# Reworked tail of the banded-attention pipeline: last two units finished on the vector engine, last unit split into halves

A Trainium2 kernel in raw Bass, reviewed for correctness before it was run.

## The reference

~~~python
import numpy as np
import jax
import jax.numpy as jnp
def _softmax(x, axis=-1):
    return jax.nn.softmax(x, axis=axis)
def _gelu(x):
    return jax.nn.gelu(x, approximate=True)
def _silu(x):
    return jax.nn.silu(x)
def _sigmoid(x):
    return jax.nn.sigmoid(x)
def _layernorm(x, axis=-1, eps=1e-05):
    m = jnp.mean(x, axis=axis, keepdims=True)
    v = jnp.var(x, axis=axis, keepdims=True)
    return (x - m) / jnp.sqrt(v + eps)
def _scatter_add(tgt, idx, src, axis=0):
    return tgt.at[idx].add(src)
def _segment_sum(src, seg, n):
    return jax.ops.segment_sum(src, seg, n)
kernel_name = 'mk_prb_d1_jaxref_r8_5249ec'
def setup_inputs(seed: int=0):
    np.random.seed(seed)
    _w = jnp.asarray
    def _L0_attn_setup():
        import jax, jax.numpy as jnp
        import numpy as np
        N_EMBD = 128
        BLOCK_SIZE = 256
        ATTN_SPAN = 32
        LN_EPS = 1e-05
        def _band_mask(T, span, dtype):
            ones = jnp.ones((T, T), dtype=dtype)
            return jnp.tril(ones, 0) * (1.0 - jnp.tril(ones, -span))
        def _layer_norm(h, w, b):
            mu = jnp.mean(h, axis=-1, keepdims=True)
            var = jnp.var(h, axis=-1, keepdims=True)
            return (h - mu) * jax.lax.rsqrt(var + LN_EPS) * w + b
        key = jax.random.key(seed)
        k_x, k_w, k_b, k_lw = jax.random.split(key, 4)
        B, T, C = (4, BLOCK_SIZE, N_EMBD)
        x = jax.random.normal(k_x, (B, T, C), dtype=jnp.float32)
        lim = 1.0 / np.sqrt(C)
        W_qkv = jax.random.uniform(k_w, (C, 3 * C), minval=-lim, maxval=lim, dtype=jnp.float32)
        b_qkv = jax.random.uniform(k_b, (3 * C,), minval=-lim, maxval=lim, dtype=jnp.float32)
        ln_w = jnp.ones((C,), dtype=jnp.float32)
        ln_b = jnp.zeros((C,), dtype=jnp.float32)
        return {'x': x, 'W_qkv': W_qkv, 'b_qkv': b_qkv, 'ln_w': ln_w, 'ln_b': ln_b}
    _L0_attn_in = _L0_attn_setup()
    def _L0_ffn_setup():
        import jax, jax.numpy as jnp
        import numpy as np
        INT4_QMAX = 7.0
        def simulate_quantize_int4(w):
            scale = jnp.max(jnp.abs(w)) / INT4_QMAX
            q = jnp.clip(jnp.round(w / scale), -8.0, 7.0)
            return q * scale
        key = jax.random.key(seed)
        k_x, k_w, k_bias, k_a, k_b = jax.random.split(key, 5)
        d_in, features, rank = (128, 128, 16)
        x = jax.random.normal(k_x, (4, 1024, d_in), dtype=jnp.float32)
        kernel = jax.random.normal(k_w, (d_in, features), dtype=jnp.float32)
        bias = jax.random.normal(k_bias, (features,), dtype=jnp.float32)
        a = jax.random.normal(k_a, (d_in, rank), dtype=jnp.float32) * (1.0 / np.sqrt(d_in))
        b = jax.random.normal(k_b, (rank, features), dtype=jnp.float32) * 0.01
        return {'x': x, 'kernel': kernel, 'bias': bias, 'a': a, 'b': b}
    _L0_ffn_in = _L0_ffn_setup()
    _d = {'L0_attn_x': _L0_attn_in['x'], 'L0_attn_W_qkv': _L0_attn_in['W_qkv'], 'L0_attn_b_qkv': _L0_attn_in['b_qkv'], 'L0_attn_ln_w': _L0_attn_in['ln_w'], 'L0_attn_ln_b': _L0_attn_in['ln_b'], 'L0_ffn_kernel': _L0_ffn_in['kernel'], 'L0_ffn_bias': _L0_ffn_in['bias'], 'L0_ffn_a': _L0_ffn_in['a'], 'L0_ffn_b': _L0_ffn_in['b']}
    _x0 = _d['L0_attn_x']
    _d['L0_attn_x'] = jax.random.normal(jax.random.fold_in(jax.random.key(seed), 1), (4, 1024, 128), dtype=_x0.dtype)
    del _x0
    return _d
def reference(L0_attn_x, L0_attn_W_qkv, L0_attn_b_qkv, L0_attn_ln_w, L0_attn_ln_b, L0_ffn_kernel, L0_ffn_bias, L0_ffn_a, L0_ffn_b):
    def _L0_attn_ref(x, W_qkv, b_qkv, ln_w, ln_b):
        import jax, jax.numpy as jnp
        import numpy as np
        N_EMBD = 128
        BLOCK_SIZE = 256
        ATTN_SPAN = 32
        LN_EPS = 1e-05
        def _band_mask(T, span, dtype):
            ones = jnp.ones((T, T), dtype=dtype)
            return jnp.tril(ones, 0) * (1.0 - jnp.tril(ones, -span))
        def _layer_norm(h, w, b):
            mu = jnp.mean(h, axis=-1, keepdims=True)
            var = jnp.var(h, axis=-1, keepdims=True)
            return (h - mu) * jax.lax.rsqrt(var + LN_EPS) * w + b
        B, T, C = x.shape
        qkv = x @ W_qkv + b_qkv
        q, k, v = jnp.split(qkv, 3, axis=-1)
        scale = np.sqrt(C * ATTN_SPAN).astype(np.float32)
        scores = jnp.einsum('bid,bjd->bij', q, k) / scale
        scores = scores * _band_mask(T, ATTN_SPAN, x.dtype)[None, :, :]
        out = jnp.einsum('bij,bjd->bid', scores, v)
        return _layer_norm(out, ln_w, ln_b)
    def _L0_ffn_ref(x, kernel, bias, a, b):
        import jax, jax.numpy as jnp
        import numpy as np
        INT4_QMAX = 7.0
        def simulate_quantize_int4(w):
            scale = jnp.max(jnp.abs(w)) / INT4_QMAX
            q = jnp.clip(jnp.round(w / scale), -8.0, 7.0)
            return q * scale
        w = simulate_quantize_int4(kernel)
        y = jnp.einsum('bsd,df->bsf', x, w) + bias
        lora = jnp.einsum('bsr,rf->bsf', jnp.einsum('bsd,dr->bsr', x, a), b)
        return y + lora
    x = L0_attn_x
    xn = _layernorm(x, axis=-1)
    x = x + _L0_attn_ref(xn, L0_attn_W_qkv, L0_attn_b_qkv, L0_attn_ln_w, L0_attn_ln_b) + _L0_ffn_ref(xn, L0_ffn_kernel, L0_ffn_bias, L0_ffn_a, L0_ffn_b)
    return x
_drawn_inputs = setup_inputs
def setup_inputs(seed=0):
    import zlib
    import numpy as np
    out = dict(_drawn_inputs(seed))
    spreads = {'L0_attn_ln_w': (1.0, 0.6), 'L0_attn_ln_b': (0.0, 0.8)}
    factors = {'L0_attn_b_qkv': 4.042, 'L0_ffn_a': 8.0, 'L0_ffn_b': 8.0}
    for name, (base, spread) in spreads.items():
        noise = np.random.default_rng([zlib.crc32(name.encode()), seed]).standard_normal(out[name].shape)
        drawn = base * np.exp(spread * noise) if base else spread * noise
        out[name] = jnp.asarray(drawn.astype(out[name].dtype))
    for name, factor in factors.items():
        out[name] = (out[name] * factor).astype(out[name].dtype)
    return out
~~~

## The kernel before

This version passed the check below.

~~~python
import concourse.bass as bass
from concourse import mybir
from contextlib import ExitStack
F32 = mybir.dt.float32
I32 = mybir.dt.int32
ALU = mybir.AluOpType
ACT = mybir.ActivationFunctionType
AX = mybir.AxisListType
def band_block_kernel(nc, x, w_qkv, b_qkv, ln_w, ln_b, w_ffn, bias_ffn, lora_a, lora_b, out):
    C = 128
    B, T, _ = x.shape
    TILES = 4
    UTOK = TILES * C
    HALFU = TILES // 2
    HEAD = 3
    UNITS = T // UTOK
    SPAN = 32
    REACH = C + SPAN
    HALF = C // 2
    RANK = lora_a.shape[1]
    EPS = 1e-5
    SCORE_SCALE = 1.0 / float(C * SPAN) ** 0.5
    QMAX = 7.0
    ROUND = 12582912.0
    TOP12 = -4096
    WARM = (10, 0, 0)
    assert UNITS == 2 and x.shape[2] == C
    x_v = x.rearrange("b (u k p) c -> b u p k c", u=UNITS, p=C)
    out_v = out.rearrange("b (u k p) c -> b u p k c", u=UNITS, p=C)
    with ExitStack() as ctx:
        def sb(name, shape, dt=F32):
            return ctx.enter_context(nc.sbuf_tensor(name, shape, dt))
        def pb(name, shape=(128, 512)):
            return ctx.enter_context(nc.psum_tensor(name, list(shape), F32))
        def sem(name):
            return ctx.enter_context(nc.semaphore(name))
        wqkv_sb = sb("wqkv_sb", [C, 3 * C])
        bqkv_row = sb("bqkv_row", [1, 3 * C])
        bias_rows = sb("bias_rows", [2, C])
        wf_raw = sb("wf_raw", [C, C])
        a_sb = sb("a_sb", [C, RANK])
        b_sb = sb("b_sb", [RANK, C])
        lnw_b = sb("lnw_b", [C, C])
        ident = sb("ident", [C, C])
        centre = sb("centre", [C, C])
        ones = sb("ones", [C, C])
        inv_rows = sb("inv_rows", [2, C])
        mask = sb("mask", [C, REACH])
        minus_half = sb("minus_half", [C, TILES])
        eps_col = sb("eps_col", [C, TILES])
        qkvT = sb("qkvT", [C, 3 * C])
        warm_out = sb("warm_out", [C, 1])
        g_sb = sb("g_sb", [C, C])
        wv_sb = sb("wv_sb", [C, C])
        aT_sb = sb("aT_sb", [RANK, C])
        wf_sb = sb("wf_sb", [C, C])
        small = sb("small", [C, 12])
        amax, gmax, q0, e7a, e7, scale, rscale, nrscale, sc_hi, sc_lo = (small[:, n:n + 1] for n in range(10))
        dmax = sb("dmax", [C, C])
        quo = sb("quo", [C, C])
        quo_hi = sb("quo_hi", [C, C])
        quo_lo = sb("quo_lo", [C, C])
        res = sb("res", [C, 4, C])
        quo2 = sb("quo2", [C, C])
        qint = sb("qint", [C, C])
        qclip = sb("qclip", [C, C])
        wq4 = sb("wq4", [C, C])
        x_sb = sb("x_sb", [C, B * UNITS * TILES, C])
        stats = [sb(f"stats{h}", [C, TILES, 6]) for h in range(2)]
        meanvar = [sb(f"meanvar{h}", [C, TILES, 2]) for h in range(2)]
        vareps = [sb(f"vareps{h}", [C, TILES]) for h in range(2)]
        rstd = [sb(f"rstd{h}", [C, TILES]) for h in range(2)]
        mr = [sb(f"mr{h}", [C, TILES]) for h in range(2)]
        shift = [sb(f"shift{h}", [C, TILES]) for h in range(2)]
        xt = [sb(f"xt{h}", [C, TILES, C]) for h in range(2)]
        xt_carry = sb("xt_carry", [C, C])
        xtT = [sb(f"xtT{h}", [C, UTOK]) for h in range(2)]
        zT = [sb(f"zT{h}", [C, UTOK]) for h in range(2)]
        sm = [sb(f"sm{h}", [C, TILES, REACH]) for h in range(2)]
        sxT = [sb(f"sxT{h}", [C, UTOK]) for h in range(2)]
        sq_junk = sb("sq_junk", [C, TILES, C])
        ssq = [sb(f"ssq{h}", [C, TILES]) for h in range(2)]
        vareps2 = [sb(f"vareps2{h}", [C, TILES]) for h in range(2)]
        rstd2 = [sb(f"rstd2{h}", [C, TILES]) for h in range(2)]
        att = [sb(f"att{h}", [C, TILES, C]) for h in range(2)]
        xy = [sb(f"xy{h}", [C, TILES, C]) for h in range(2)]
        res_out = [sb(f"res_out{h}", [C, TILES, C]) for h in range(2)]
        w_ps = pb("w_ps")
        xT_ps = pb("xT_ps")
        z_ps = pb("z_ps")
        s_ps = [pb(f"s_ps{n}") for n in range(2)]
        sx_ps = pb("sx_ps")
        o_ps = [pb("o_ps"), w_ps]
        y_ps = pb("y_ps")
        wqkv_in, bqkv_in, biasf_in, lnb_in, wf_in, a_in, b_in, lnw_in = (
            sem(n) for n in ("wqkv_in", "bqkv_in", "biasf_in", "lnb_in", "wf_in", "a_in", "b_in", "lnw_in"))
        x_first_in = sem("x_first_in")
        x_in = [sem(f"x_in{h}") for h in range(2)]
        stored = [sem(f"stored{h}") for h in range(2)]
        ones_set = sem("ones_set")
        ident_set = sem("ident_set")
        centre_set = sem("centre_set")
        mask_set = sem("mask_set")
        pool_chain = sem("pool_chain")
        s_ps_zeroed = sem("s_ps_zeroed")
        qkvT_done = sem("qkvT_done")
        qkvT_ready = sem("qkvT_ready")
        aT_done = sem("aT_done")
        aT_ready = sem("aT_ready")
        g_done = sem("g_done")
        g_ready = sem("g_ready")
        wv_done = sem("wv_done")
        wv_ready = sem("wv_ready")
        dmax_ready = sem("dmax_ready")
        gmax_done = sem("gmax_done")
        dve_chain = sem("dve_chain")
        wq4_ready = sem("wq4_ready")
        wf_done = sem("wf_done")
        wf_ready = sem("wf_ready")
        bn_done = sem("bn_done")
        stats_ready = sem("stats_ready")
        vareps_chain = sem("vareps_chain")
        rstd_ready = sem("rstd_ready")
        shift_chain = sem("shift_chain")
        shift_ready = sem("shift_ready")
        xt_head_ready = sem("xt_head_ready")
        xt_tail_ready = sem("xt_tail_ready")
        carry_ready = sem("carry_ready")
        xT_done = sem("xT_done")
        xtT_ready = sem("xtT_ready")
        z_done = sem("z_done")
        zT_ready = sem("zT_ready")
        s_done = sem("s_done")
        sm_ready = sem("sm_ready")
        sx_done = sem("sx_done")
        sxT_ready = sem("sxT_ready")
        o_done = sem("o_done")
        ssq_ready = sem("ssq_ready")
        rstd2_chain = sem("rstd2_chain")
        rstd2_ready = sem("rstd2_ready")
        att_ready = sem("att_ready")
        y_done = sem("y_done")
        xy_ready = sem("xy_ready")
        res_ready = [sem(f"res_ready{h}") for h in range(2)]
        def unit_of_x(i, h, k, count=1):
            first = (2 * i + h) * TILES + k
            if isinstance(first, int):
                return x_sb[:, first:first + count, :]
            return x_sb[:, bass.ds(first, count), :]
        block = ctx.enter_context(nc.Block())
        @block.sync
        def _(sp):
            for h in range(UNITS):
                sp.sem_inc(stored[h], 16)
            sp.dma_start(x_sb[:, 0:HALFU, :], x_v[0, 0, :, 0:HALFU, :]).then_inc(x_first_in, 16)
            sp.dma_start(x_sb[:, HALFU:TILES, :], x_v[0, 0, :, HALFU:TILES, :]).then_inc(x_in[0], 16)
            sp.dma_start(bqkv_row[:, :], b_qkv.rearrange("(a n) -> a n", a=1)).then_inc(bqkv_in, 16)
            sp.dma_start(x_sb[:, TILES:2 * TILES, :], x_v[0, 1]).then_inc(x_in[1], 16)
            sp.dma_start(a_sb[:, :], lora_a).then_inc(a_in, 16)
            sp.wait_ge(x_in[0], 16)
            sp.dma_start(x_sb[:, 2 * TILES:3 * TILES, :], x_v[1, 0]).then_inc(x_in[0], 16)
            sp.dma_start(b_sb[:, :], lora_b).then_inc(b_in, 16)
            sp.dma_start(bias_rows[0:1, :], bias_ffn.rearrange("(a n) -> a n", a=1)).then_inc(biasf_in, 16)
            sp.dma_start(bias_rows[1:2, :], ln_b.rearrange("(a n) -> a n", a=1)).then_inc(lnb_in, 16)
            sp.wait_ge(x_in[1], 16)
            sp.dma_start(x_sb[:, 3 * TILES:4 * TILES, :], x_v[1, 1]).then_inc(x_in[1], 16)
            sp.dma_start(lnw_b[:, :], ln_w.rearrange("(a n) -> a n", a=1).to_broadcast([C, C])).then_inc(lnw_in, 16)
            with sp.Fori(2, B) as i:
                for h in range(UNITS):
                    sp.wait_ge(x_in[h], 16 * i)
                    sp.dma_start(x_sb[:, bass.ds((2 * i + h) * TILES, TILES), :], x_v[i, h]).then_inc(x_in[h], 16)
            with sp.Fori(0, B) as i:
                for h in range(UNITS):
                    sp.wait_ge(res_ready[h], i + 1)
                    sp.dma_start(out_v[i, h], res_out[h][:, :, :]).then_inc(stored[h], 16)
            for h in range(UNITS):
                sp.wait_ge(stored[h], 16 * (B + 1))
        @block.gpsimd
        def _(pool):
            nc.gpsimd.memset(ones[:, :], 1.0).then_inc(ones_set, 1)
            nc.gpsimd.memset(centre[:, :], -1.0 / C)
            nc.gpsimd.memset(inv_rows[:, :], 1.0 / C)
            nc.gpsimd.memset(ident[:, :], 0.0)
            nc.gpsimd.memset(minus_half[:, :], -0.5)
            nc.gpsimd.memset(eps_col[:, :], EPS)
            nc.gpsimd.memset(mask[:, :], 1.0).then_inc(pool_chain, 1)
            pool.wait_ge(pool_chain, 1)
            nc.gpsimd.affine_select(out=centre[:, :], in_=centre[:, :], compare_op=ALU.not_equal,
                                    fill=1.0 - 1.0 / C, base=0, pattern=[[-1, C]],
                                    channel_multiplier=1).then_inc(centre_set, 1)
            nc.gpsimd.affine_select(out=ident[:, :], in_=ident[:, :], compare_op=ALU.not_equal, fill=1.0,
                                    base=0, pattern=[[-1, C]], channel_multiplier=1).then_inc(ident_set, 1)
            nc.gpsimd.affine_select(out=mask[:, :], in_=mask[:, :], compare_op=ALU.is_ge, fill=0.0,
                                    base=0, pattern=[[1, REACH]], channel_multiplier=-1).then_inc(pool_chain, 1)
            pool.wait_ge(pool_chain, 2)
            nc.gpsimd.affine_select(out=mask[:, :], in_=mask[:, :], compare_op=ALU.is_ge, fill=0.0,
                                    base=SPAN - 1, pattern=[[-1, REACH]],
                                    channel_multiplier=1).then_inc(mask_set, 1)
            def inverse_deviation(i, h):
                u = 2 * i + h
                pool.wait_ge(stats_ready, u + 1)
                if not isinstance(u, int) or u >= 2:
                    pool.wait_ge(xt_head_ready, u - 1)
                nc.gpsimd.tensor_tensor(vareps[h][:, :], meanvar[h][:, :, 1], eps_col[:, :],
                                        ALU.add).then_inc(vareps_chain, 1)
                pool.wait_ge(vareps_chain, u + 1)
                nc.gpsimd.tensor_tensor(rstd[h][:, :], vareps[h][:, :], minus_half[:, :],
                                        ALU.pow).then_inc(rstd_ready, 1)
            def second_norm(i, h):
                u = 2 * i + h
                pool.wait_ge(ssq_ready, u + 1)
                nc.gpsimd.tensor_tensor(vareps2[h][:, :], ssq[h][:, :], eps_col[:, :],
                                        ALU.add).then_inc(rstd2_chain, 1)
                pool.wait_ge(rstd2_chain, u + 1)
                nc.gpsimd.tensor_tensor(rstd2[h][:, :], vareps2[h][:, :], minus_half[:, :],
                                        ALU.pow).then_inc(rstd2_ready, 1)
            def finish(i, h):
                u = 2 * i + h
                pool.wait_ge(att_ready, u + 1)
                pool.wait_ge(xy_ready, u + 1)
                pool.wait_ge(stored[h], 16 * (i + 1))
                nc.gpsimd.tensor_tensor(res_out[h][:, :, :], att[h][:, :, :], xy[h][:, :, :],
                                        ALU.add).then_inc(res_ready[h], 1)
            for u in range(3):
                inverse_deviation(u // 2, u % 2)
            with pool.Fori(0, B - 2) as i:
                for h in range(UNITS):
                    inverse_deviation(*((i + 1, 1), (i + 2, 0))[h])
                    second_norm(i, h)
                    finish(i, h)
            for u in range(2 * (B - 2), 2 * B):
                if u == 2 * (B - 2):
                    inverse_deviation(B - 1, 1)
                second_norm(u // 2, u % 2)
                finish(u // 2, u % 2)
        @block.scalar
        def _(act):
            act.dma_start(wqkv_sb[:, :], w_qkv).then_inc(wqkv_in, 16)
            act.dma_start(wf_raw[:, :], w_ffn).then_inc(wf_in, 16)
            act.wait_ge(ones_set, 1)
            nc.scalar.activation(warm_out[:, :], ones[:, 0:1], ACT.Square)
            def evacuate_xT(i, h):
                act.wait_ge(xT_done, 2 * i + h + 1)
                nc.scalar.activation(xtT[h][:, :], xT_ps[:, :], ACT.Copy).then_inc(xtT_ready, 1)
            def evacuate_z(i, h):
                act.wait_ge(z_done, 2 * i + h + 1)
                nc.scalar.activation(zT[h][:, :], z_ps[:, :], ACT.Copy).then_inc(zT_ready, 1)
            def evacuate_sx(i, h):
                act.wait_ge(sx_done, 2 * i + h + 1)
                nc.scalar.activation(sxT[h][:, :], sx_ps[:, :], ACT.Copy).then_inc(sxT_ready, 1)
            def square_sums(i, h):
                act.wait_ge(o_done, 2 * i + h + 1)
                for k in range(TILES):
                    last = nc.scalar.activation(sq_junk[:, k, :], o_ps[h][:, k * C:(k + 1) * C], ACT.Square,
                                                scale=float(C) ** -0.5,
                                                accum_out=ssq[h][:, k:k + 1])
                last.then_inc(ssq_ready, 1)
            def keep_carry(i):
                act.wait_ge(xt_tail_ready, 2 * i + 1)
                if not isinstance(i, int) or i > 0:
                    act.wait_ge(sx_done, 2 * i)
                nc.scalar.activation(xt_carry[:, :], xt[0][:, TILES - 1, :], ACT.Copy).then_inc(carry_ready, 1)
            def normalise(i, h, k, head=HEAD):
                if k == 0:
                    act.wait_ge(shift_ready, 2 * i + h + 1)
                ins = nc.scalar.activation(xt[h][:, k:k + 1, :], unit_of_x(i, h, k), ACT.Identity,
                                           scale=rstd[h][:, k:k + 1], bias=shift[h][:, k:k + 1])
                if k == head - 1:
                    ins.then_inc(xt_head_ready, 1)
            act.wait_ge(qkvT_done, 1)
            nc.scalar.activation(qkvT[:, :], w_ps[:, 0:3 * C], ACT.Copy).then_inc(qkvT_ready, 1)
            for k in range(HALFU):
                normalise(0, 0, k, HALFU)
            act.wait_ge(g_done, 1)
            nc.scalar.activation(g_sb[:, :], z_ps[:, 0:C], ACT.Copy, scale=SCORE_SCALE).then_inc(g_ready, 1)
            evacuate_xT(0, 0)
            act.wait_ge(aT_done, 1)
            nc.scalar.activation(aT_sb[:, :], y_ps[0:RANK, 0:C], ACT.Copy).then_inc(aT_ready, 1)
            act.wait_ge(wv_done, 1)
            nc.scalar.activation(wv_sb[:, :], o_ps[0][:, 0:C], ACT.Copy).then_inc(wv_ready, 1)
            keep_carry(0)
            evacuate_z(0, 0)
            def step(i, h, following, second):
                if following:
                    evacuate_xT(*following)
                evacuate_sx(i, h)
                if second:
                    normalise(*second, 0)
                if following:
                    evacuate_z(*following)
                if second:
                    normalise(*second, 1)
                square_sums(i, h)
                if second:
                    normalise(*second, 2)
                if h and following:
                    keep_carry(i + 1)
            for k in range(HEAD):
                normalise(0, 1, k)
            evacuate_xT(0, 1)
            evacuate_sx(0, 0)
            normalise(1, 0, 0)
            evacuate_z(0, 1)
            normalise(1, 0, 1)
            square_sums(0, 0)
            act.wait_ge(wf_done, 1)
            nc.scalar.activation(wf_sb[:, :], w_ps[:, 0:C], ACT.Copy).then_inc(wf_ready, 1)
            normalise(1, 0, 2)
            with act.Fori(0, B - 2) as i:
                step(i, 1, (i + 1, 0), (i + 1, 1))
                step(i + 1, 0, (i + 1, 1), (i + 2, 0))
            step(B - 2, 1, (B - 1, 0), (B - 1, 1))
            step(B - 1, 0, (B - 1, 1), None)
            step(B - 1, 1, None, None)
        @block.vector
        def _(dve):
            def link(count, ins):
                ins.then_inc(dve_chain, 1)
                dve.wait_ge(dve_chain, count)
            def moments(i, h):
                dve.wait_ge(x_in[h], 16 * (i + 1))
                for k in range(TILES):
                    last = nc.vector.bn_stats(stats[h][:, k, :], unit_of_x(i, h, k))
                last.then_inc(bn_done, 1)
            def aggregate(h):
                for k in range(TILES):
                    last = nc.vector.bn_aggr(meanvar[h][:, k, :], stats[h][:, k, :])
                last.then_inc(stats_ready, 1)
            def make_shift(i, h):
                u = 2 * i + h
                dve.wait_ge(rstd_ready, u + 1)
                nc.vector.scalar_tensor_tensor(mr[h][:, :], meanvar[h][:, :, 0], -1.0, rstd[h][:, :],
                                               ALU.mult, ALU.mult).then_inc(shift_chain, 1)
                dve.wait_ge(shift_chain, u + 1)
                nc.vector.tensor_scalar(shift[h][:, :], mr[h][:, :], 1.0, None, ALU.add).then_inc(shift_ready, 1)
            def normalise(i, h, head=HEAD):
                u = 2 * i + h
                if not isinstance(u, int) or u >= 2:
                    dve.wait_ge(sx_done, u - 1)
                    if h == 0:
                        dve.wait_ge(carry_ready, i)
                dve.wait_ge(shift_ready, u + 1)
                for k in range(head, TILES):
                    last = nc.vector.tensor_scalar(xt[h][:, k:k + 1, :], unit_of_x(i, h, k), rstd[h][:, k:k + 1],
                                                   shift[h][:, k:k + 1], ALU.mult, ALU.add)
                last.then_inc(xt_tail_ready, 1)
            def mask_scores(i, h, n):
                dve.wait_ge(s_done, 2 * (2 * i + h) + n + 1)
                nc.vector.tensor_tensor(
                    sm[h][:, 2 * n:2 * n + 2, :],
                    s_ps[n][:, 0:2 * REACH].rearrange("p (k r) -> p k r", k=2),
                    mask[:, :].unsqueeze(1).to_broadcast([C, 2, REACH]), ALU.mult).then_inc(sm_ready, 1)
            def add_residual(i, h):
                dve.wait_ge(y_done, 2 * i + h + 1)
                nc.vector.tensor_tensor(xy[h][:, :, :], y_ps[:, :].rearrange("p (k c) -> p k c", k=TILES),
                                        unit_of_x(i, h, 0, TILES), ALU.add).then_inc(xy_ready, 1)
            def second_norm(i, h):
                dve.wait_ge(rstd2_ready, 2 * i + h + 1)
                for k in range(TILES):
                    last = nc.vector.scalar_tensor_tensor(att[h][:, k, :], o_ps[h][:, k * C:(k + 1) * C],
                                                          rstd2[h][:, k:k + 1], lnw_b[:, :], ALU.mult, ALU.mult)
                last.then_inc(att_ready, 1)
            nc.vector.memset(s_ps[0][:, :], 0.0)
            nc.vector.memset(s_ps[1][:, :], 0.0).then_inc(s_ps_zeroed, 1)
            dve.wait_ge(x_first_in, 16)
            for k in range(TILES):
                if k == HALFU:
                    dve.wait_ge(x_in[0], 16)
                last = nc.vector.bn_stats(stats[0][:, k, :], x_sb[:, k, :])
            last.then_inc(bn_done, 1)
            dve.wait_ge(bn_done, 1)
            aggregate(0)
            dve.wait_ge(wf_in, 16)
            link(1, nc.vector.tensor_reduce(amax, wf_raw[:, :], AX.X, ALU.max, apply_absolute_value=True))
            dve.wait_ge(ident_set, 1)
            nc.vector.tensor_scalar(dmax[:, :], ident[:, :], amax, None, ALU.mult).then_inc(dmax_ready, 1)
            moments(0, 1)
            make_shift(0, 0)
            normalise(0, 0, HALFU)
            dve.wait_ge(bn_done, 2)
            aggregate(1)
            dve.wait_ge(gmax_done, 1)
            link(2, nc.vector.tensor_reduce(gmax, sx_ps[:, 0:C], AX.X, ALU.max))
            link(3, nc.vector.tensor_scalar(q0, gmax, 1.0 / QMAX, None, ALU.mult))
            link(4, nc.vector.scalar_tensor_tensor(e7a, q0, -(QMAX + 1.0), gmax, ALU.mult, ALU.add))
            link(5, nc.vector.tensor_tensor(e7, e7a, q0, ALU.add))
            link(6, nc.vector.scalar_tensor_tensor(scale, e7, 1.0 / QMAX, q0, ALU.mult, ALU.add))
            link(7, nc.vector.reciprocal(rscale, scale))
            nc.vector.tensor_scalar(nrscale, rscale, -1.0, None, ALU.mult)
            link(8, nc.vector.tensor_scalar(sc_hi.bitcast(I32), scale.bitcast(I32), TOP12, None, ALU.bitwise_and))
            nc.vector.tensor_tensor(sc_lo, scale, sc_hi, ALU.subtract)
            link(9, nc.vector.tensor_scalar(quo[:, :], wf_raw[:, :], rscale, None, ALU.mult))
            make_shift(0, 1)
            normalise(0, 1)
            moments(1, 0)
            dve.wait_ge(bn_done, 3)
            aggregate(0)
            dve.wait_ge(mask_set, 1)
            for n in range(2):
                mask_scores(0, 0, n)
            link(10, nc.vector.tensor_scalar(quo_hi[:, :].bitcast(I32), quo[:, :].bitcast(I32), TOP12, None,
                                             ALU.bitwise_and))
            nc.vector.scalar_tensor_tensor(res[:, 0, :], quo_hi[:, :], sc_hi, wf_raw[:, :], ALU.mult, ALU.subtract)
            link(11, nc.vector.tensor_tensor(quo_lo[:, :], quo[:, :], quo_hi[:, :], ALU.subtract))
            link(12, nc.vector.scalar_tensor_tensor(res[:, 1, :], quo_hi[:, :], sc_lo, res[:, 0, :], ALU.mult, ALU.add))
            link(13, nc.vector.scalar_tensor_tensor(res[:, 2, :], quo_lo[:, :], sc_hi, res[:, 1, :], ALU.mult, ALU.add))
            link(14, nc.vector.scalar_tensor_tensor(res[:, 3, :], quo_lo[:, :], sc_lo, res[:, 2, :], ALU.mult, ALU.add))
            link(15, nc.vector.scalar_tensor_tensor(quo2[:, :], res[:, 3, :], nrscale, quo[:, :], ALU.mult, ALU.add))
            make_shift(1, 0)
            link(16, nc.vector.tensor_scalar(qint[:, :], quo2[:, :], ROUND, ROUND, ALU.add, ALU.subtract))
            link(17, nc.vector.tensor_scalar(qclip[:, :], qint[:, :], QMAX, -QMAX - 1.0, ALU.min, ALU.max))
            nc.vector.tensor_scalar(wq4[:, :], qclip[:, :], scale, None, ALU.mult).then_inc(wq4_ready, 1)
            def step(i, h, following, second, third):
                if third:
                    moments(*third)
                    dve.wait_ge(bn_done, 2 * third[0] + third[1] + 1)
                if second:
                    normalise(*second)
                if third:
                    aggregate(third[1])
                if following:
                    for n in range(2):
                        mask_scores(*following, n)
                if third:
                    make_shift(*third)
                add_residual(i, h)
                second_norm(i, h)
            dve.wait_ge(lnw_in, 16)
            with dve.Fori(0, B - 2) as i:
                step(i, 0, (i, 1), (i + 1, 0), (i + 1, 1))
                step(i, 1, (i + 1, 0), (i + 1, 1), (i + 2, 0))
            step(B - 2, 0, (B - 2, 1), (B - 1, 0), (B - 1, 1))
            step(B - 2, 1, (B - 1, 0), (B - 1, 1), None)
            step(B - 1, 0, (B - 1, 1), None, None)
            step(B - 1, 1, None, None, None)
        @block.tensor
        def _(pe):
            def used(counter, u):
                if not isinstance(u, int) or u > 0:
                    pe.wait_ge(counter, u)
            def transpose_unit(i, h):
                u = 2 * i + h
                pe.wait_ge(xt_head_ready, u + 1)
                pe.wait_ge(xt_tail_ready, u + 1)
                used(xtT_ready, u)
                for k in range(TILES):
                    last = nc.tensor.transpose(xT_ps[:, k * C:(k + 1) * C], xt[h][:, k, :], ident[:, :])
                last.then_inc(xT_done, 1)
            def project_z(i, h):
                u = 2 * i + h
                pe.wait_ge(xtT_ready, u + 1)
                used(zT_ready, u)
                nc.tensor.matmul(z_ps[:, :], g_sb[:, :], xtT[h][:, :], start=True, stop=True).then_inc(z_done, 1)
            def scores(i, h):
                u = 2 * i + h
                pe.wait_ge(zT_ready, u + 1)
                for n in range(2):
                    used(sm_ready, 2 * u - 1 + n)
                    for k in (2 * n, 2 * n + 1):
                        for a in range(2):
                            key = k * C + a * HALF
                            queries = min(HALF + SPAN, UTOK - key)
                            col = (k - 2 * n) * REACH + a * HALF
                            last = nc.tensor.matmul(s_ps[n][a * HALF:(a + 1) * HALF, col:col + queries],
                                                    xtT[h][:, key:key + HALF], zT[h][:, key:key + queries],
                                                    start=True, stop=True)
                    if n == 1 and h == 1:
                        last = nc.tensor.matmul(s_ps[1][HALF:C, REACH + C:2 * REACH], xtT[0][:, UTOK - HALF:UTOK],
                                                zT[1][:, 0:SPAN], start=True, stop=True)
                    last.then_inc(s_done, 1)
            def mix_tokens(i, h):
                u = 2 * i + h
                pe.wait_ge(sm_ready, 2 * u + 2)
                used(sxT_ready, u)
                if h:
                    pe.wait_ge(carry_ready, i + 1)
                for k in range(TILES):
                    queries = min(REACH, UTOK - k * C)
                    last = nc.tensor.matmul(sx_ps[:, k * C:k * C + queries], xt[h][:, k, :], sm[h][:, k, 0:queries],
                                            start=(k == 0), stop=(k == TILES - 1 and not h), skip_group_check=True)
                if h:
                    last = nc.tensor.matmul(sx_ps[:, 0:SPAN], xt_carry[:, :], sm[h][:, TILES - 1, C:REACH],
                                            start=False, stop=True, skip_group_check=True)
                last.then_inc(sx_done, 1)
            def attention_out(i, h):
                u = 2 * i + h
                pe.wait_ge(sxT_ready, u + 1)
                used(att_ready, u - 1)
                for k in range(TILES):
                    last = nc.tensor.matmul(o_ps[h][:, k * C:(k + 1) * C], sxT[h][:, k * C:(k + 1) * C], wv_sb[:, :],
                                            start=True, stop=True)
                last.then_inc(o_done, 1)
            def ffn(i, h):
                u = 2 * i + h
                used(xy_ready, u)
                for k in range(TILES):
                    last = nc.tensor.matmul(y_ps[:, k * C:(k + 1) * C], xtT[h][:, k * C:(k + 1) * C], wf_sb[:, :],
                                            start=True, stop=True)
                last.then_inc(y_done, 1)
            def keep_busy(count, bank):
                for _ in range(count):
                    nc.tensor.matmul(bank[:, 0:C], ones[:, :], ones[:, :], start=True, stop=True)
            pe.wait_ge(ones_set, 1)
            keep_busy(WARM[0], o_ps[0])
            pe.wait_ge(centre_set, 1)
            pe.wait_ge(wqkv_in, 16)
            pe.wait_ge(bqkv_in, 16)
            for n in range(3):
                cols = slice(n * C, (n + 1) * C)
                nc.tensor.matmul(w_ps[:, cols], wqkv_sb[:, cols], centre[:, :], start=True, stop=False)
                last = nc.tensor.matmul(w_ps[:, cols], bqkv_row[:, cols], inv_rows[0:1, :], start=False, stop=True)
            last.then_inc(qkvT_done, 1)
            pe.wait_ge(dmax_ready, 1)
            nc.tensor.matmul(sx_ps[:, 0:C], ones[:, :], dmax[:, :], start=True, stop=True).then_inc(gmax_done, 1)
            pe.wait_ge(qkvT_ready, 1)
            nc.tensor.matmul(z_ps[:, 0:C], qkvT[:, 0:C], qkvT[:, C:2 * C], start=True, stop=True).then_inc(g_done, 1)
            keep_busy(WARM[1], w_ps)
            pe.wait_ge(ident_set, 1)
            transpose_unit(0, 0)
            pe.wait_ge(a_in, 16)
            nc.tensor.matmul(y_ps[0:RANK, 0:C], a_sb[:, :], centre[:, :], start=True, stop=True).then_inc(aT_done, 1)
            nc.tensor.matmul(o_ps[0][:, 0:C], qkvT[:, 2 * C:3 * C], centre[:, :], start=True, stop=True).then_inc(wv_done, 1)
            keep_busy(WARM[2], w_ps)
            pe.wait_ge(g_ready, 1)
            project_z(0, 0)
            pe.wait_ge(s_ps_zeroed, 1)
            scores(0, 0)
            transpose_unit(0, 1)
            pe.wait_ge(gmax_done, 1)
            pe.wait_ge(dve_chain, 2)
            mix_tokens(0, 0)
            project_z(0, 1)
            pe.wait_ge(wv_ready, 1)
            attention_out(0, 0)
            scores(0, 1)
            pe.wait_ge(wq4_ready, 1)
            pe.wait_ge(aT_ready, 1)
            pe.wait_ge(b_in, 16)
            pe.wait_ge(biasf_in, 16)
            pe.wait_ge(lnb_in, 16)
            nc.tensor.matmul(w_ps[:, 0:C], centre[:, :], wq4[:, :], start=True, stop=False)
            nc.tensor.matmul(w_ps[:, 0:C], aT_sb[:, :], b_sb[:, :], start=False, stop=False)
            nc.tensor.matmul(w_ps[:, 0:C], inv_rows[:, :], bias_rows[:, :], start=False, stop=True).then_inc(wf_done, 1)
            pe.wait_ge(wf_ready, 1)
            ffn(0, 0)
            def step(i, h, following):
                if following:
                    transpose_unit(*following)
                mix_tokens(i, h)
                if following:
                    project_z(*following)
                attention_out(i, h)
                if following:
                    scores(*following)
                ffn(i, h)
            step(0, 1, (1, 0))
            with pe.Fori(0, B - 2) as i:
                step(i + 1, 0, (i + 1, 1))
                step(i + 1, 1, (i + 2, 0))
            step(B - 1, 0, (B - 1, 1))
            step(B - 1, 1, None)
_INS = ['L0_attn_x', 'L0_attn_W_qkv', 'L0_attn_b_qkv', 'L0_attn_ln_w', 'L0_attn_ln_b',
        'L0_ffn_kernel', 'L0_ffn_bias', 'L0_ffn_a', 'L0_ffn_b']
_OUTS = [((4, 1024, 128), 'float32')]
def kernel(**inputs):
    import numpy as _np
    import concourse.bacc as _bacc
    from concourse import mybir as _mybir
    from concourse.bass_utils import run_bass_kernel_spmd as _run
    nc = _bacc.Bacc("TRN2", target_bir_lowering=False, num_devices=1)
    arrays, args = {}, []
    for name in _INS:
        a = _np.ascontiguousarray(inputs[name])
        arrays[f"in_{name}_dram"] = a
        args.append(nc.dram_tensor(f"in_{name}_dram", a.shape, _mybir.dt.from_np(a.dtype), kind="ExternalInput").ap())
    for i, (shape, dtype) in enumerate(_OUTS):
        dt = _mybir.dt.from_np(_np.dtype(dtype))
        args.append(nc.dram_tensor(f"out_{i}_dram", shape, dt, kind="ExternalOutput").ap())
    band_block_kernel(nc, *args)
    r = _run(nc, [arrays], core_ids=[0])
    got = tuple(r.results[0][f"out_{i}_dram"] for i in range(len(_OUTS)))
    return got[0]
~~~

## The change

The change shortens the drain of the pipeline after the last loop. For the last unit, token mixing, evacuation, output projection and square sums run in two halves of 256 tokens, each in its own PSUM bank, so that PE, ACT and DVE overlap. For the last two units, DVE multiplies by the layer-norm weight before the inverse deviation is known, then fuses the `rstd2` scaling with the residual add and writes `res_out` itself. The very last store is issued as two halves.

~~~diff
--- before.py
+++ after.py
@@ -11,8 +11,9 @@
     B, T, _ = x.shape
     TILES = 4
     UTOK = TILES * C
     HALFU = TILES // 2
+    HTOK = HALFU * C
     HEAD = 3
     UNITS = T // UTOK
     SPAN = 32
     REACH = C + SPAN
@@ -91,8 +92,10 @@
         s_ps = [pb(f"s_ps{n}") for n in range(2)]
         sx_ps = pb("sx_ps")
         o_ps = [pb("o_ps"), w_ps]
         y_ps = pb("y_ps")
+        last_sx = (sx_ps, z_ps)
+        last_o = (w_ps, xT_ps)
         wqkv_in, bqkv_in, biasf_in, lnb_in, wf_in, a_in, b_in, lnw_in = (
             sem(n) for n in ("wqkv_in", "bqkv_in", "biasf_in", "lnb_in", "wf_in", "a_in", "b_in", "lnw_in"))
         x_first_in = sem("x_first_in")
         x_in = [sem(f"x_in{h}") for h in range(2)]
@@ -141,8 +144,13 @@
         att_ready = sem("att_ready")
         y_done = sem("y_done")
         xy_ready = sem("xy_ready")
         res_ready = [sem(f"res_ready{h}") for h in range(2)]
+        half_sx_done = sem("half_sx_done")
+        half_sxT_ready = sem("half_sxT_ready")
+        half_o_done = sem("half_o_done")
+        half_ssq_ready = sem("half_ssq_ready")
+        weighted = sem("weighted")
         def unit_of_x(i, h, k, count=1):
             first = (2 * i + h) * TILES + k
             if isinstance(first, int):
                 return x_sb[:, first:first + count, :]
@@ -168,14 +176,20 @@
             with sp.Fori(2, B) as i:
                 for h in range(UNITS):
                     sp.wait_ge(x_in[h], 16 * i)
                     sp.dma_start(x_sb[:, bass.ds((2 * i + h) * TILES, TILES), :], x_v[i, h]).then_inc(x_in[h], 16)
-            with sp.Fori(0, B) as i:
+            with sp.Fori(0, B - 1) as i:
                 for h in range(UNITS):
                     sp.wait_ge(res_ready[h], i + 1)
                     sp.dma_start(out_v[i, h], res_out[h][:, :, :]).then_inc(stored[h], 16)
-            for h in range(UNITS):
-                sp.wait_ge(stored[h], 16 * (B + 1))
+            sp.wait_ge(res_ready[0], B)
+            sp.dma_start(out_v[B - 1, 0], res_out[0][:, :, :]).then_inc(stored[0], 16)
+            for n in range(2):
+                half = slice(n * HALFU, (n + 1) * HALFU)
+                sp.wait_ge(res_ready[1], B + n)
+                sp.dma_start(out_v[B - 1, 1, :, half, :], res_out[1][:, half, :]).then_inc(stored[1], 16)
+            sp.wait_ge(stored[0], 16 * (B + 1))
+            sp.wait_ge(stored[1], 16 * (B + 2))
         @block.gpsimd
         def _(pool):
             nc.gpsimd.memset(ones[:, :], 1.0).then_inc(ones_set, 1)
             nc.gpsimd.memset(centre[:, :], -1.0 / C)
@@ -207,9 +221,12 @@
                 nc.gpsimd.tensor_tensor(rstd[h][:, :], vareps[h][:, :], minus_half[:, :],
                                         ALU.pow).then_inc(rstd_ready, 1)
             def second_norm(i, h):
                 u = 2 * i + h
-                pool.wait_ge(ssq_ready, u + 1)
+                if isinstance(u, int) and u == 2 * B - 1:
+                    pool.wait_ge(half_ssq_ready, 2)
+                else:
+                    pool.wait_ge(ssq_ready, u + 1)
                 nc.gpsimd.tensor_tensor(vareps2[h][:, :], ssq[h][:, :], eps_col[:, :],
                                         ALU.add).then_inc(rstd2_chain, 1)
                 pool.wait_ge(rstd2_chain, u + 1)
                 nc.gpsimd.tensor_tensor(rstd2[h][:, :], vareps2[h][:, :], minus_half[:, :],
@@ -231,9 +248,10 @@
             for u in range(2 * (B - 2), 2 * B):
                 if u == 2 * (B - 2):
                     inverse_deviation(B - 1, 1)
                 second_norm(u // 2, u % 2)
-                finish(u // 2, u % 2)
+                if u < 2 * (B - 1):
+                    finish(u // 2, u % 2)
         @block.scalar
         def _(act):
             act.dma_start(wqkv_sb[:, :], w_qkv).then_inc(wqkv_in, 16)
             act.dma_start(wf_raw[:, :], w_ffn).then_inc(wf_in, 16)
@@ -310,9 +328,19 @@
                 step(i, 1, (i + 1, 0), (i + 1, 1))
                 step(i + 1, 0, (i + 1, 1), (i + 2, 0))
             step(B - 2, 1, (B - 1, 0), (B - 1, 1))
             step(B - 1, 0, (B - 1, 1), None)
-            step(B - 1, 1, None, None)
+            for n in range(2):
+                act.wait_ge(half_sx_done, n + 1)
+                nc.scalar.activation(sxT[1][:, n * HTOK:(n + 1) * HTOK], last_sx[n][:, 0:HTOK],
+                                     ACT.Copy).then_inc(half_sxT_ready, 1)
+            for n in range(2):
+                act.wait_ge(half_o_done, n + 1)
+                for k in range(HALFU):
+                    col = n * HALFU + k
+                    last = nc.scalar.activation(sq_junk[:, col, :], last_o[n][:, k * C:(k + 1) * C], ACT.Square,
+                                                scale=float(C) ** -0.5, accum_out=ssq[1][:, col:col + 1])
+                last.then_inc(half_ssq_ready, 1)
         @block.vector
         def _(dve):
             def link(count, ins):
                 ins.then_inc(dve_chain, 1)
@@ -359,8 +387,22 @@
                 for k in range(TILES):
                     last = nc.vector.scalar_tensor_tensor(att[h][:, k, :], o_ps[h][:, k * C:(k + 1) * C],
                                                           rstd2[h][:, k:k + 1], lnw_b[:, :], ALU.mult, ALU.mult)
                 last.then_inc(att_ready, 1)
+            def weight(i, h, n, tiles, bank):
+                nc.vector.tensor_tensor(att[h][:, n:n + tiles, :],
+                                        bank[:, 0:tiles * C].rearrange("p (k c) -> p k c", k=tiles),
+                                        lnw_b[:, :].unsqueeze(1).to_broadcast([C, tiles, C]),
+                                        ALU.mult).then_inc(weighted, 1)
+            def finish(i, h):
+                dve.wait_ge(rstd2_ready, 2 * i + h + 1)
+                dve.wait_ge(stored[h], 16 * (i + 1))
+                dve.wait_ge(xy_ready, 2 * i + h + 1)
+                for k in range(TILES):
+                    last = nc.vector.scalar_tensor_tensor(res_out[h][:, k, :], att[h][:, k, :], rstd2[h][:, k:k + 1],
+                                                          xy[h][:, k, :], ALU.mult, ALU.add)
+                    if k == TILES - 1 or (h == 1 and k == HALFU - 1):
+                        last.then_inc(res_ready[h], 1)
             nc.vector.memset(s_ps[0][:, :], 0.0)
             nc.vector.memset(s_ps[1][:, :], 0.0).then_inc(s_ps_zeroed, 1)
             dve.wait_ge(x_first_in, 16)
             for k in range(TILES):
@@ -430,10 +472,22 @@
                 step(i, 0, (i, 1), (i + 1, 0), (i + 1, 1))
                 step(i, 1, (i + 1, 0), (i + 1, 1), (i + 2, 0))
             step(B - 2, 0, (B - 2, 1), (B - 1, 0), (B - 1, 1))
             step(B - 2, 1, (B - 1, 0), (B - 1, 1), None)
-            step(B - 1, 0, (B - 1, 1), None, None)
-            step(B - 1, 1, None, None, None)
+            for n in range(2):
+                mask_scores(B - 1, 1, n)
+            dve.wait_ge(ssq_ready, 2 * B - 1)
+            weight(B - 1, 0, 0, TILES, o_ps[0])
+            add_residual(B - 1, 0)
+            dve.wait_ge(weighted, 1)
+            finish(B - 1, 0)
+            dve.wait_ge(half_ssq_ready, 1)
+            weight(B - 1, 1, 0, HALFU, last_o[0])
+            add_residual(B - 1, 1)
+            dve.wait_ge(half_ssq_ready, 2)
+            weight(B - 1, 1, HALFU, HALFU, last_o[1])
+            dve.wait_ge(weighted, 3)
+            finish(B - 1, 1)
         @block.tensor
         def _(pe):
             def used(counter, u):
                 if not isinstance(u, int) or u > 0:
@@ -557,9 +611,31 @@
             with pe.Fori(0, B - 2) as i:
                 step(i + 1, 0, (i + 1, 1))
                 step(i + 1, 1, (i + 2, 0))
             step(B - 1, 0, (B - 1, 1))
-            step(B - 1, 1, None)
+            pe.wait_ge(sm_ready, 4 * B)
+            pe.wait_ge(carry_ready, B)
+            pe.wait_ge(sxT_ready, 2 * B - 1)
+            pe.wait_ge(zT_ready, 2 * B)
+            for n in range(2):
+                first = n * HALFU
+                spill = xt_carry[:, :] if n == 0 else xt[1][:, first - 1, :]
+                spill_tile = (first - 1) % TILES
+                nc.tensor.matmul(last_sx[n][:, 0:REACH], xt[1][:, first, :], sm[1][:, first, :],
+                                 start=True, stop=False, skip_group_check=True)
+                nc.tensor.matmul(last_sx[n][:, 0:SPAN], spill, sm[1][:, spill_tile, C:REACH],
+                                 start=False, stop=False, skip_group_check=True)
+                nc.tensor.matmul(last_sx[n][:, C:HTOK], xt[1][:, first + 1, :], sm[1][:, first + 1, 0:C],
+                                 start=False, stop=True, skip_group_check=True).then_inc(half_sx_done, 1)
+            pe.wait_ge(att_ready, 2 * B - 2)
+            for n in range(2):
+                pe.wait_ge(half_sxT_ready, n + 1)
+                for k in range(HALFU):
+                    col = n * HTOK + k * C
+                    last = nc.tensor.matmul(last_o[n][:, k * C:(k + 1) * C], sxT[1][:, col:col + C], wv_sb[:, :],
+                                            start=True, stop=True)
+                last.then_inc(half_o_done, 1)
+            ffn(B - 1, 1)
 _INS = ['L0_attn_x', 'L0_attn_W_qkv', 'L0_attn_b_qkv', 'L0_attn_ln_w', 'L0_attn_ln_b',
         'L0_ffn_kernel', 'L0_ffn_bias', 'L0_ffn_a', 'L0_ffn_b']
 _OUTS = [((4, 1024, 128), 'float32')]
 def kernel(**inputs):
~~~

## The check

The check is the build for the chip, then a run in the instruction-level simulator with its race detector on. The run must end, and the outputs must be finite and agree with the reference within bounds. The ways it can end:

A. it passes
B. a data race: two accesses to the same memory (SBUF, PSUM or DRAM) that nothing orders, a PSUM bank conflict among them
C. a semaphore race: a wait that different increments can meet, or an increment or clear that is not ordered with a wait and can change what the wait sees
D. deadlock or hang: instructions wait on each other for ever, whether the build finds the cycle, the simulator stops, or the run times out
E. NaN or inf turns up in an output or on the way
F. wrong values: finite, but they differ from the reference by more than the check allows
G. a read of memory that was never written or still holds another tile's data, or an access out of bounds
H. the build refuses the kernel: no space, an operand or instruction that the hardware rules do not allow, or a check of the builder such as low-precision accumulation
I. the chip stops the program with an error

## The review, before the run

Numbers used: B=4, units u=0..7. The new tail covers u=6 and u=7.

**Reuse of `att` and `xy`, now without the `rstd2_ready` wait in front (least trusted place).** `weight(B - 1, 0, ...)` overwrites `att[0]` after waiting only `ssq_ready` 7. The last reader is Pool's `finish` for u=4. DVE's `step(B - 2, 1, ...)` has already waited `rstd2_ready` 6. Pool raises that count in `second_norm` of u=5, after `finish` of u=4 in its program order. So `att[0]` and `xy[0]` are free. The old `add_residual` relied on the same chain.

For u=7, DVE's own `finish(B - 1, 0)` waits `rstd2_ready` 7, which Pool raises after `finish` of u=5. So `att[1]` and `xy[1]` are free.

**PSUM banks.** Eight tensors fill eight banks, so each reused bank needs its old reader closed.
- `sx_ps`: ACT's copy for u=6, closed by `pe.wait_ge(sxT_ready, 2 * B - 1)`.
- `z_ps`: ACT's copy for u=7, closed by `pe.wait_ge(zT_ready, 2 * B)`.
- `w_ps`: DVE's read for u=5, closed by `pe.wait_ge(att_ready, 2 * B - 2)`. ACT's squares of u=5 precede it through `ssq_ready` and `rstd2_ready`.
- `xT_ps`: ACT's copy for u=7, closed by `xtT_ready` 8 in `project_z`.
- `y_ps`: `ffn(B - 1, 1)` waits `xy_ready` 7.

DVE reads `o_ps[0]` after `ssq_ready` 7, and each half bank after `half_ssq_ready` 1 or 2. ACT has therefore left the bank. While one half is read, PE writes another bank.

**Accumulation.** The first matmul of each half has `start=True` and writes columns 0:160, clearing the written-bits of the whole bank. The spill adds to 0:32. The third matmul covers 128:256, adding on 128:160 and overwriting 160:256. The old `mix_tokens` relied on the same rule, which the Trainium skill's page "PSUM — Partial Sum Buffer" describes.

For n=0 the spill is `xt_carry` with `sm[1][:, 3, C:REACH]`, where the carry scores live. For n=1 it is tile 1 with its own columns 128:160. Both match the old index map.

**Counts.**
- `att_ready` ends at 6; its largest wait is 6.
- `ssq_ready` ends at 7; Pool's u=7 branch uses `half_ssq_ready` 2 instead, and u is a Python int there.
- `rstd2_chain` and `rstd2_ready` still reach 8.
- `weighted` reaches 3, with waits of 1 and 3.
- Nobody waits for 8 on `sx_done`, `sxT_ready` or `o_done`.
- `stored[0]` is 16+64=80 and `stored[1]` is 16+48+32=96, as waited.

**Two engines on `res_ready`.** Pool gives 3 increments per parity. DVE adds 1 for h=0 and 2 for h=1. DVE first waits `stored[h]` 64, which follows SP's wait for 3, so no earlier wait can be met by DVE.

The two last stores share `stored[1]` in flight, but the only later wait asks for the full 96.

**`res_out`.** DVE's writes follow the third store through `stored[h]` 64. The first half store reads tiles 0:2 while DVE writes tiles 2:4, which are disjoint.

**Other buffers.**
- `ssq[1]`: Pool's read for u=5 precedes `att_ready` 6, which PE waits for before the half output matmuls.
- `rstd2[h]`: Pool's `finish` of u=4 and u=5 waits `att_ready` before the next write.
- `sxT[1]`: ACT waits `half_sx_done`, later in PE order than its last reader.

**Cycles.** PE's `ffn(B - 1, 1)` needs `xy_ready` 7. DVE gives that before waiting for any half. `att_ready` 6 and `sm_ready` 16 come earlier still. No cycle was found.

**Operands and numerics.** `weight` takes one PSUM input and one broadcast SBUF input, as `mask_scores` does. `o*lnw*rstd2+xy` only reorders fp32 products, and `ln_b` is already in the FFN bias row. Same-engine reads of fresh results are covered by `weighted` and `xy_ready`.

Chances: A 91%, B 3%, C 2%, D 1%, E 0.3%, F 1.2%, G 0.5%, H 0.8%, I 0.2%.

Forecast: A.

## The result

The version passed the check.

## An earlier try

An earlier version of this change failed with a data race:

~~~text
PsumBankConflict: PSUM bank conflict (core 0): DVE READ(o_ps) and the earlier Activation READ(o_ps) both use PSUM bank 6, partitions 0-31, and nothing orders them: the earlier instruction is Activation instruction #86 and engine DVE is only synchronized with Activation instructions through #82. Two engines may not access one 2048-byte PSUM bank within the same 32-partition quadrant at the same time, reads included and whether or not their bytes overlap (here partitions 0-127 on Activation and 0-127 on DVE): the bank is one single-ported RAM per partition and the hardware does not arbitrate. On trn2 the NEFF runs to completion and NRT reports TRAINIUM_NC_ERROR_TYPE_PSUM_COLLISION (NRT_EXEC_COMPLETED_WITH_ERR, code 1004), a colliding read can return corrupted data and a colliding Activation or DVE write is mostly dropped; measured for every pairing of a PE write, an Activation read or write and a DVE read or write in one block, clean across quadrants and across banks. Order the two with a semaphore wait, or put them on different banks. (neuron-cc's scheduler fences such pairs, in a pass concourse does not run; Tile serializes the accesses to each PSUM bank.)
[cut]
~~~

From that version to this one:

~~~diff
--- before.py
+++ after.py
@@ -148,7 +148,8 @@
         half_sx_done = sem("half_sx_done")
         half_sxT_ready = sem("half_sxT_ready")
         half_o_done = sem("half_o_done")
-        half_weighted = sem("half_weighted")
+        half_ssq_ready = sem("half_ssq_ready")
+        weighted = sem("weighted")
         def unit_of_x(i, h, k, count=1):
             first = (2 * i + h) * TILES + k
             if isinstance(first, int):
@@ -221,7 +222,10 @@
                                         ALU.pow).then_inc(rstd_ready, 1)
             def second_norm(i, h):
                 u = 2 * i + h
-                pool.wait_ge(ssq_ready, u + 1)
+                if isinstance(u, int) and u == 2 * B - 1:
+                    pool.wait_ge(half_ssq_ready, 2)
+                else:
+                    pool.wait_ge(ssq_ready, u + 1)
                 nc.gpsimd.tensor_tensor(vareps2[h][:, :], ssq[h][:, :], eps_col[:, :],
                                         ALU.add).then_inc(rstd2_chain, 1)
                 pool.wait_ge(rstd2_chain, u + 1)
@@ -335,7 +339,7 @@
                     col = n * HALFU + k
                     last = nc.scalar.activation(sq_junk[:, col, :], last_o[n][:, k * C:(k + 1) * C], ACT.Square,
                                                 scale=float(C) ** -0.5, accum_out=ssq[1][:, col:col + 1])
-            last.then_inc(ssq_ready, 1)
+                last.then_inc(half_ssq_ready, 1)
         @block.vector
         def _(dve):
             def link(count, ins):
@@ -388,7 +392,7 @@
                 nc.vector.tensor_tensor(att[h][:, n:n + tiles, :],
                                         bank[:, 0:tiles * C].rearrange("p (k c) -> p k c", k=tiles),
                                         lnw_b[:, :].unsqueeze(1).to_broadcast([C, tiles, C]),
-                                        ALU.mult).then_inc(half_weighted, 1)
+                                        ALU.mult).then_inc(weighted, 1)
             def finish(i, h):
                 dve.wait_ge(rstd2_ready, 2 * i + h + 1)
                 dve.wait_ge(stored[h], 16 * (i + 1))
@@ -471,16 +475,17 @@
             step(B - 2, 1, (B - 1, 0), (B - 1, 1), None)
             for n in range(2):
                 mask_scores(B - 1, 1, n)
-            dve.wait_ge(o_done, 2 * B - 1)
+            dve.wait_ge(ssq_ready, 2 * B - 1)
             weight(B - 1, 0, 0, TILES, o_ps[0])
             add_residual(B - 1, 0)
-            dve.wait_ge(half_weighted, 1)
+            dve.wait_ge(weighted, 1)
             finish(B - 1, 0)
-            for n in range(2):
-                dve.wait_ge(half_o_done, n + 1)
-                weight(B - 1, 1, n * HALFU, HALFU, last_o[n])
+            dve.wait_ge(half_ssq_ready, 1)
+            weight(B - 1, 1, 0, HALFU, last_o[0])
             add_residual(B - 1, 1)
-            dve.wait_ge(half_weighted, 3)
+            dve.wait_ge(half_ssq_ready, 2)
+            weight(B - 1, 1, HALFU, HALFU, last_o[1])
+            dve.wait_ge(weighted, 3)
             finish(B - 1, 1)
         @block.tensor
         def _(pe):
~~~

## Which parts matter

Each of these was run through the same check:

- the change without its part at lines 172 to 177 (from `with sp.Fori(0, B) as i:`) of the kernel before: failed with a data race ("RaceCondition: Single-core race (core 0) / READ(res_out1) without proper synchronization with prior op WRITE(res_out1) which is DVE instruction #171, but this READ is only synchronized with DVE instructions through #170. The current op is SDMA packets on HWDGE queue of SP (qSPDynamicHW) engines 0,1,2,3,4,5,6,7,8,9,10,11,12,13,14,15 (#22 on engine 0). / Prior Instruction I-801 : DVE TensorScalarPtr out=[dt.float32@res_out1_set+256:[[512, 128], [1, 128]]] in=[dt.float32@att1_set+256:[[512, 128], [1, 128]], dt.float32@rstd21_set+2:[[4, 128], [1, 1]], dt.flo")
- the change without its part at lines 434 to 561 (from `step(B - 1, 0, (B - 1, 1), None, None)`) of the kernel before: deadlocked ("DeadlockException: Deadlock detected! / simulate(): machine quiescent with 22 timeline(s) still parked — deadlock: /   core 0 I-1097: parked on SemWait { wait: SyncWait { sync_type: semaphore, id: 149, ant_name: Some("sxT_ready"), wait_mode: sem_ge_imm, wait_value: Some(8), wait_reg: None }, receive_overhead_ns: 12 }")

## Why

**Two readers of one PSUM bank: `o_ps[0]`, then `w_ps` and `xT_ps`.** In the kernel before, DVE read the attention output only after `rstd2_ready`. Pool raises that from `ssq`, so ACT's squares were already done. The new `weight` multiplies before `rstd2` exists, and that implied order is lost.

The earlier try waited `dve.wait_ge(o_done, 2 * B - 1)`. That orders DVE behind PE but not behind ACT, which waits for the same `o_done`. The run stopped with "DVE READ(o_ps) and the earlier Activation READ(o_ps) both use PSUM bank 6".

This version waits `dve.wait_ge(ssq_ready, 2 * B - 1)`, a count of 7 raised by ACT's last square of unit 6. Both halves of unit 7 had the same gap behind `half_o_done`. They now wait for `half_ssq_ready` 1 and 2. The earlier run names only `o_ps`, so the half banks under the old waits are not run separately.

**Pool's matching wait.** ACT now raises `half_ssq_ready` for unit 7, so `ssq_ready` ends at 7. `pool.wait_ge(half_ssq_ready, 2)` replaces a wait for 8. Leaving the old wait would hang Pool (not run).

**The split last store.** DVE raises `res_ready[1]` twice in its last `finish`, after tiles 1 and 3, so the count passes from 3 to 4 to 5. SP stores tiles 0:2 at `B` and tiles 2:4 at `B + 1`.

With SP's part left out, its old full store starts at 4. The run reports a read of `res_out1` synchronized only through DVE #170, against a write by #171. That write has `res_out1_set+256` and `rstd21_set+2`, which is tile 2.

**Counters that changed hands.** With the DVE and PE tails left out, the run deadlocked on `sxT_ready` 8. ACT, after `step(B - 1, 0, (B - 1, 1), None)`, has raised `sxT_ready` to 7 and next stands at `act.wait_ge(half_sx_done, n + 1)`. The old PE tail runs `mix_tokens`, which raises `sx_done`, and then `attention_out`, which waits for `sxT_ready` 8. PE waits for ACT, and ACT waits for a `half_sx_done` that the old PE tail never raises.

**Bank reuse by PE.** `last_o[0]` is `w_ps`, which is `o_ps[1]`, read by DVE for unit 5. `attention_out` for unit 6 waited only for `att_ready` 5, and `pe.wait_ge(att_ready, 2 * B - 2)` names the read that must be over. PE's earlier wait for `sm_ready` 16 already implies it, because DVE's `mask_scores` for unit 7 follows its `second_norm` for unit 5 in program order. `xT_ps` is free through `xtT_ready` 8 in `project_z`. The waits for `sxT_ready` 7 and `zT_ready` 8 repeat ones PE passed in `attention_out` and `scores`.

**Accumulation per half.** The first matmul starts the group on columns 0:160. The second adds on 0:32. The third adds on 128:160 and overwrites 160:256, whose written-bits the start cleared. The Trainium skill's PSUM page gives that rule. A start on the third matmul would lose tile spill on 128:160 (not run).

**`att`, `xy` and `res_out`.** Pool's `finish` for units 4 and 5 precedes its raises of `rstd2_ready` to 6 and 7, which DVE waits for before overwriting parity 0 and parity 1. `dve.wait_ge(stored[h], 16 * (i + 1))` is 64, the preset 16 plus three stores. It also keeps DVE's first `res_ready` increment behind SP's wait for 3.

**Not settled.** No run removes the `att_ready` wait, the `stored` wait or the matmul flags one at a time. Those arguments rest on the code and on the complete version passing.

## On a chip

No chip run is shown. The Trainium skill's PSUM page says colliding accesses on a chip, read against read included, raise an error and can return wrong data; the code orders the new ACT and DVE reads with semaphores, so the pass gives no reason to expect that. Run time and the accuracy of the chip's arithmetic remain unmeasured.

## The review in hindsight

The forecast was right. The deciding step was: "DVE reads `o_ps[0]` after `ssq_ready` 7, and each half bank after `half_ssq_ready` 1 or 2. ACT has therefore left the bank." That is the place where the earlier try failed, and the review asked for the order against the other reader, not only against the PE write.

The treatment of `res_ready` was sound too. It counted both parities, showed that DVE's increments cannot meet an earlier SP wait, and noted that the first half store and DVE's later writes cover disjoint tiles. The run without SP's part confirms that this split is load-bearing.

The ranking is a modest weakness. The least trust went to `att` and `xy`, for the missing `rstd2_ready` wait. The same missing wait also removed the order between ACT's squares and DVE's read of the bank, and that deserved first place over one sentence. In addition, the lines quoted for `sx_ps` and `z_ps` repeat waits PE had already passed. The `att_ready` wait is likewise implied, by PE's wait for `sm_ready` 16. The conclusion holds.

## What to carry to other kernels

When a step is moved ahead of a result it used to wait for, list every order that the old wait implied, and find what still gives each one or add a wait for it. If two engines read one PSUM bank in the same 32-partition quadrant, the second must wait for the first reader's completion, because the producer's semaphore orders neither reader against the other. When an increment is split or moved to a new semaphore, recount every waiter on every engine: one run with the old consumer raced on the unfinished half, and one with the old producer deadlocked.
